# Rescheduling of statistics, filter and halo work across four engine streams of the fused pair-mix and blur kernel

A Trainium2 kernel in raw Bass, reviewed for correctness before it was run.

## The reference

~~~python
import numpy as np
import jax
import jax.numpy as jnp
def _softmax(x, axis=-1):
    return jax.nn.softmax(x, axis=axis)
def _gelu(x):
    return jax.nn.gelu(x, approximate=True)
def _silu(x):
    return jax.nn.silu(x)
def _sigmoid(x):
    return jax.nn.sigmoid(x)
def _layernorm(x, axis=-1, eps=1e-05):
    m = jnp.mean(x, axis=axis, keepdims=True)
    v = jnp.var(x, axis=axis, keepdims=True)
    return (x - m) / jnp.sqrt(v + eps)
def _scatter_add(tgt, idx, src, axis=0):
    return tgt.at[idx].add(src)
def _segment_sum(src, seg, n):
    return jax.ops.segment_sum(src, seg, n)
kernel_name = 'mk_conv_preact_d2_conv_nchw256_r4_9e6244'
def setup_inputs(seed: int=0):
    np.random.seed(seed)
    _w = jnp.asarray
    def _rec_inputs():
        import jax
        import jax.numpy as jnp
        _gk = jax.random.key(seed)
        x = -0.000125 + 0.9999 * jax.random.normal(jax.random.fold_in(_gk, 1), (2, 64, 64, 64), jnp.float32)
        return x
    x = _rec_inputs()
    def _L0_conv_setup():
        import jax, jax.numpy as jnp
        import numpy as np
        B, N, D = (2, 64, 64)
        key = jax.random.key(seed)
        ks = jax.random.split(key, 9)
        s = 1.0 / np.sqrt(D)
        return {'pair_repr': jax.random.normal(ks[0], (B, N, N, D), dtype=jnp.float32), 'Wa': jax.random.uniform(ks[1], (D, D), jnp.float32, -s, s), 'ba': jax.random.uniform(ks[2], (D,), jnp.float32, -s, s), 'Wb': jax.random.uniform(ks[3], (D, D), jnp.float32, -s, s), 'bb': jax.random.uniform(ks[4], (D,), jnp.float32, -s, s), 'Wg': jax.random.uniform(ks[5], (D, D), jnp.float32, -s, s), 'bg': jax.random.uniform(ks[6], (D,), jnp.float32, -s, s), 'Wo': jax.random.uniform(ks[7], (D, D), jnp.float32, -s, s), 'bo': jax.random.uniform(ks[8], (D,), jnp.float32, -s, s)}
    _L0_conv_all = _L0_conv_setup()
    _L0_conv_in = {k: v for k, v in _L0_conv_all.items() if k in ('Wa', 'ba', 'Wb', 'bb', 'Wg', 'bg', 'Wo', 'bo')}
    del _L0_conv_all
    def _L1_conv_setup():
        import jax, jax.numpy as jnp
        import numpy as np
        from jax import lax
        B, C, H, W = (8, 64, 32, 32)
        KS = 4
        key = jax.random.key(seed)
        x = jax.random.normal(key, (B, C, H, W), dtype=jnp.float32)
        k1 = jnp.array([1.0, 3.0, 3.0, 1.0], dtype=jnp.float32)
        k2 = jnp.outer(k1, k1)
        k2 = k2 / k2.sum() * 4.0
        filt = jnp.broadcast_to(k2[None, None, :, :], (C, 1, KS, KS)).astype(jnp.float32)
        return {'x': x, 'filt': filt}
    _L1_conv_all = _L1_conv_setup()
    _L1_conv_in = {k: v for k, v in _L1_conv_all.items() if k in ('filt',)}
    del _L1_conv_all
    return {'x': x, 'L0_conv_Wa': _L0_conv_in['Wa'], 'L0_conv_ba': _L0_conv_in['ba'], 'L0_conv_Wb': _L0_conv_in['Wb'], 'L0_conv_bb': _L0_conv_in['bb'], 'L0_conv_Wg': _L0_conv_in['Wg'], 'L0_conv_bg': _L0_conv_in['bg'], 'L0_conv_Wo': _L0_conv_in['Wo'], 'L0_conv_bo': _L0_conv_in['bo'], 'L1_conv_filt': _L1_conv_in['filt']}
def reference(x, L0_conv_Wa, L0_conv_ba, L0_conv_Wb, L0_conv_bb, L0_conv_Wg, L0_conv_bg, L0_conv_Wo, L0_conv_bo, L1_conv_filt):
    import jax
    import jax.numpy as jnp
    def _L0_conv_ref(pair_repr, Wa, ba, Wb, bb, Wg, bg, Wo, bo):
        import jax, jax.numpy as jnp
        import numpy as np
        B, N, D = (2, 64, 64)
        a = pair_repr @ Wa + ba
        b = pair_repr @ Wb + bb
        g = jax.nn.sigmoid(pair_repr @ Wg + bg)
        ab = jnp.einsum('bijk,bikl->bijl', a, b)
        return g * ab @ Wo + bo
    def _L1_conv_ref(x, filt):
        import jax, jax.numpy as jnp
        import numpy as np
        from jax import lax
        B, C, H, W = (8, 64, 32, 32)
        KS = 4
        k = filt.shape[-1]
        c = x.shape[1]
        pad = k - 2
        p0 = (pad + 1) // 2
        p1 = pad // 2
        return lax.conv_general_dilated(x, filt, window_strides=(2, 2), padding=((p0, p1 + 1), (p0, p1 + 1)), lhs_dilation=(2, 2), dimension_numbers=('NCHW', 'OIHW', 'NCHW'), feature_group_count=c)
    def _gn(v, G=32, eps=1e-05):
        B_, C_, H_, W_ = v.shape
        g = v.reshape(B_, G, C_ // G, H_, W_)
        m = jnp.mean(g, axis=(2, 3, 4), keepdims=True)
        s = jnp.var(g, axis=(2, 3, 4), keepdims=True)
        return ((g - m) / jnp.sqrt(s + eps)).reshape(v.shape)
    def _ln_c(v, eps=1e-06):
        m = jnp.mean(v, axis=1, keepdims=True)
        s = jnp.var(v, axis=1, keepdims=True)
        return (v - m) / jnp.sqrt(s + eps)
    def _ln_t(v, eps=1e-05):
        m = jnp.mean(v, axis=-1, keepdims=True)
        s = jnp.var(v, axis=-1, keepdims=True)
        return (v - m) / jnp.sqrt(s + eps)
    def _to_tokens(v):
        B_, C_, H_, W_ = v.shape
        return v.reshape(B_, C_, H_ * W_).transpose(0, 2, 1)
    def _from_tokens(t, like):
        B_, C_, H_, W_ = like.shape
        return t.transpose(0, 2, 1).reshape(B_, C_, H_, W_)
    x = x + _L0_conv_ref(_gn(x), L0_conv_Wa, L0_conv_ba, L0_conv_Wb, L0_conv_bb, L0_conv_Wg, L0_conv_bg, L0_conv_Wo, L0_conv_bo)
    x = x + _L1_conv_ref(_gn(x), L1_conv_filt)
    return x
_drawn_inputs = setup_inputs
def setup_inputs(seed=0):
    import zlib
    import numpy as np
    out = dict(_drawn_inputs(seed))
    spreads = {}
    factors = {}
    for name, (base, spread) in spreads.items():
        noise = np.random.default_rng([zlib.crc32(name.encode()), seed]).standard_normal(out[name].shape)
        drawn = base * np.exp(spread * noise) if base else spread * noise
        out[name] = jnp.asarray(drawn.astype(out[name].dtype))
    for name, factor in factors.items():
        out[name] = (out[name] * factor).astype(out[name].dtype)
    return out
~~~

## The kernel before

This version passed the check below.

~~~python
import numpy as np
import concourse.bass as bass
from concourse import mybir
from contextlib import ExitStack
WAVES = 4
ROWS = 8
CH = 4
TAPS = 16
def place():
    p = np.arange(128)
    return p // 8, p % 8
def mask_columns():
    p = np.arange(128)
    c, q = place()
    average = (c[:, None] // 2 == c[None, :] // 2) / 16.0
    above = (p[:, None] == p[None, :] + 1) & (q[None, :] != 7)
    bottom = average * (q == 7)[None, :]
    return [m.astype(np.float32) for m in (average, np.eye(128), above, bottom)]
def parameter_columns(Wa, ba, Wb, bb, Wg, bg, Wo, bo, filt):
    order = (8 * np.arange(8)[None, :] + np.arange(8)[:, None]).reshape(64)
    wa = np.concatenate([Wa[:, order]] * 2, axis=0)
    wg, wb, wo = (np.concatenate([m] * 2, axis=0) for m in (Wg, Wb, Wo))
    cols = np.tile(np.stack([ba[order], bg], axis=1), (2, 1))
    rows = np.tile(np.concatenate([bb, bo])[None, :], (128, 1))
    channel = 16 * np.arange(WAVES)[None, :] + place()[0][:, None]
    taps = filt.reshape(64, TAPS)[channel].reshape(128, WAVES * TAPS)
    return [wa, wg, wb, wo, cols, rows, taps]
def preact_pair_mix_blur(nc, x, params, out):
    fp32 = mybir.dt.float32
    ALU = mybir.AluOpType
    ACT = mybir.ActivationFunctionType
    B, C, H, D = x.shape
    UNITS = 2 * WAVES
    LAST = WAVES - 1
    EPS = 1e-5
    def slab_view(image, w, b):
        return image[b, 16 * w:16 * w + 16, :, :].rearrange("c (q r) d -> (c q) (r d)", r=ROWS)
    ctx = ExitStack()
    with ctx:
        def sb(name, shape):
            return ctx.enter_context(nc.sbuf_tensor(name, shape, fp32))
        def pb(name, shape):
            return ctx.enter_context(nc.psum_tensor(name, shape, fp32))
        def sem(name):
            return ctx.enter_context(nc.semaphore(name))
        par = sb("par", [128, params.shape[1]])
        ends = np.cumsum([0, 128, 128, 128, 128, 64, 64, 64, 64, 2, 2 * D, WAVES * TAPS]).tolist()
        average, ident, above, bottom, W_A, W_G, W_B, W_O, bcol, brow, ftap = (
            par[:, a:b] for a, b in zip(ends, ends[1:]))
        MASKS = ends[2]
        bb = brow[:, 0:D].rearrange("p (b n d) -> p b n d", b=1, n=1)
        bo = brow[:, D:2 * D].rearrange("p (n d) -> p n d", n=1)
        ftap = ftap.rearrange("p (w a b) -> p w a b", w=WAVES, a=4)
        xs = sb("xs", [128, WAVES, 2, ROWS, D])
        gn = sb("gn", [128, WAVES, ROWS, 2, D])
        xb = sb("xb", [128, WAVES, 2, ROWS, D])
        rt = sb("rt", [128, WAVES, ROWS * 128])
        at = sb("at", [128, 2, 2, CH, D])
        bsb = sb("bsb", [128, 2, 2, CH, D])
        gate = sb("gate", [128, 2, 2, 256])
        zt = sb("zt", [128, WAVES, ROWS * 128])
        x1 = sb("x1", [128, WAVES, 2, ROWS + 1, D + 1])
        x1b = sb("x1b", [128, ROWS, D])
        y = sb("y", [128, WAVES, 2, ROWS, D])
        prod = sb("prod", [128, 2, 2, ROWS, D])
        part = sb("part", [128, 2, WAVES, 2, 6])
        mv = sb("mv", [128, 2, WAVES, 2, 2])
        minus = sb("minus", [128, 2, 2, WAVES, 2])
        nmu = minus[:, :, 0, :, :]
        dev = sb("dev", [128, 2, WAVES, 2])
        square = sb("square", [128, 2, WAVES, 2])
        veps = sb("veps", [128, 2, WAVES, 2])
        rstd = sb("rstd", [128, 2, WAVES, 2])
        coef = sb("coef", [128, WAVES, 2, 5])
        terms = sb("terms", [128, WAVES, 2, 5])
        beta = coef[:, :, :, 4]
        taps = terms[:, :, 0, 0:4]
        tsum = sb("tsum", [128, WAVES])
        diag = sb("diag", [128, 4, 128])
        half = sb("half", [128, 4])
        warm = sb("warm", [128, 1])
        zeros = sb("zeros", [128, 128])
        ps_ag = pb("ps_ag", [128, 2, 512])
        ps_ab = pb("ps_ab", [128, 2, 512])
        ps_ot = pb("ps_ot", [128, 2, 512])
        ps_f = pb("ps_f", [128, 512])
        ps_s = pb("ps_s", [128, 512])
        last_acc = ps_ab[:, 1, :].rearrange("p (r d) -> p r d", d=D)
        MEANS, SQUARES, COPY = 0, 16, 24
        def below(w):
            return (ps_ot[:, 0, 0:2 * D] if w == LAST else ps_f[:, 0:2 * D]).rearrange("p (b d) -> p b d", b=2)
        masks_in, params_in = sem("masks_in"), sem("params_in")
        xs_in = [[sem(f"xs_in{w}_{b}") for b in range(2)] for w in range(WAVES)]
        stored = sem("stored")
        half_set, zeros_set = sem("half_set"), sem("zeros_set")
        dve_step, pool_step = sem("dve_step"), sem("pool_step")
        to_stat, stat_done, veps_ready = sem("to_stat"), sem("stat_done"), sem("veps_ready")
        minus_ready = sem("minus_ready")
        rstd_done, gn0_ready, gn_ready, xb_ready = sem("rstd_done"), sem("gn0_ready"), sem("gn_ready"), sem("xb_ready")
        t_done, rt_ready, rt0_dve = sem("t_done"), sem("rt_ready"), sem("rt0_dve")
        a_done, at_ready = sem("a_done"), sem("at_ready")
        b_done, bsb_ready = sem("b_done"), sem("bsb_ready")
        g_done, gate_ready = sem("g_done"), sem("gate_ready")
        ab_done, zt_ready = sem("ab_done"), sem("zt_ready")
        o_done, x1_ready = sem("o_done"), sem("x1_ready")
        taps_ready, diag_ready, nt_ready = sem("taps_ready"), sem("diag_ready"), sem("nt_ready")
        tsum_ready = sem("tsum_ready")
        pad_ready, halo_done, halo_ready = sem("pad_ready"), sem("halo_done"), sem("halo_ready")
        coef_ready, prod_ready = sem("coef_ready"), sem("prod_ready")
        base0_ready, base1_ready = sem("base0_ready"), sem("base1_ready")
        right_ready = sem("right_ready")
        add_done, y_dve = sem("add_done"), sem("y_dve")
        last_base, last_sum, last_shift = sem("last_base"), sem("last_sum"), sem("last_shift")
        block = ctx.enter_context(nc.Block())
        XJOBS = [range(0, 1), range(1, 2), range(2, 4)]
        X1JOB = len(XJOBS)
        def nth(job, step):
            return 2 * job + step + 1
        def job_of(tile, job):
            k, ws = (0, XJOBS[job]) if job < X1JOB else (1, range(job - X1JOB, job - X1JOB + 1))
            cols = tile[:, k, ws.start:ws.stop]
            return cols.rearrange("p w b -> p (w b)") if len(cols.shape) == 3 else cols.rearrange("p w b s -> p (w b) s")
        def both_of(job):
            k, ws = (0, XJOBS[job]) if job < X1JOB else (1, range(job - X1JOB, job - X1JOB + 1))
            return minus[:, k, :, ws.start:ws.stop, :].rearrange("p s w b -> p s (w b)")
        def columns(job):
            return 2 * len(XJOBS[job]) if job < X1JOB else 2
        def unit_of(wave, n):
            return wave.rearrange("p (r t n x) -> p n t r x", r=ROWS, t=2, n=2)[:, n]
        def by_row(half):
            return half.rearrange("p t (r x) -> p t r x", r=ROWS)
        def rows_of(wave, n):
            return wave.rearrange("p (i r q) -> p i r q", r=ROWS, q=8)[:, :, 4 * n:4 * n + 4, :]
        def by_image(bank):
            return bank.rearrange("p (r i q) -> p i r q", r=4, q=8)
        @block.sync
        def _(sp):
            def load(w, b):
                sp.dma_start(xs[:, w, b, :, :].rearrange("p r d -> p (r d)"),
                             slab_view(x, w, b)).then_inc(xs_in[w][b], 16)
            load(0, 0)
            load(0, 1)
            sp.dma_start(par[:, 0:MASKS], params[:, 0:MASKS]).then_inc(masks_in, 16)
            for b in range(2):
                load(1, b)
            sp.dma_start(par[:, MASKS:], params[:, MASKS:]).then_inc(params_in, 16)
            for w in range(2, WAVES):
                for b in range(2):
                    load(w, b)
            def store(w, b):
                sp.dma_start(slab_view(out, w, b),
                             y[:, w, b, :, :].rearrange("p r d -> p (r d)")).then_inc(stored, 16)
            for w in range(LAST):
                for b in range(2):
                    sp.wait_ge(add_done, 2 * w + b + 1)
                    store(w, b)
            for b in range(2):
                sp.wait_ge(y_dve, b + 1)
                store(LAST, b)
            sp.wait_ge(stored, 16 * 2 * WAVES)
        @block.gpsimd
        def _(pool):
            own_steps = [0]
            def link(ins):
                own_steps[0] += 1
                ins.then_inc(pool_step, 1)
                pool.wait_ge(pool_step, own_steps[0])
            def inverse_root(job):
                pool.wait_ge(veps_ready, job + 1)
                nc.gpsimd.tensor_tensor(job_of(rstd, job), job_of(veps, job), half[:, 0:columns(job)],
                                        ALU.pow).then_inc(rstd_done, 1)
            def filter_coefs(w):
                inverse_root(X1JOB + w)
                pool.wait_ge(rstd_done, X1JOB + w + 1)
                pool.wait_ge(nt_ready, w + 1)
                last = nc.gpsimd.tensor_tensor(
                    coef[:, w, :, :], terms[:, w, :, :],
                    rstd[:, 1, w, :].rearrange("p (b o) -> p b o", o=1).broadcast_to([128, 2, 5]), ALU.mult)
                if w < LAST:
                    link(last)
                    last = nc.gpsimd.tensor_scalar(coef[:, w, :, 0], coef[:, w, :, 0], 1.0, 1.0, ALU.add, ALU.mult)
                last.then_inc(coef_ready, 1)
            def filter_base(w):
                pool.wait_ge(coef_ready, w + 1)
                nc.gpsimd.tensor_scalar(y[:, w, 0, :, :], x1[:, w, 0, 0:ROWS, 0:D], coef[:, w, 0, 0:1], beta[:, w, 0:1],
                                        ALU.mult, ALU.add).then_inc(base0_ready, 1)
            def normalise(w):
                for b in range(2):
                    last = nc.gpsimd.tensor_scalar(gn[:, w, :, b, :], xs[:, w, b, :, :], nmu[:, 0, w, b:b + 1],
                                                   rstd[:, 0, w, b:b + 1], ALU.add, ALU.mult)
                last.then_inc(gn_ready, 1)
            def add_bo(w):
                for b in range(2):
                    pool.wait_ge(xs_in[w][b], 16)
                    nc.gpsimd.tensor_tensor(xb[:, w, b, :, :], xs[:, w, b, :, :],
                                            bo.broadcast_to([128, ROWS, D]), ALU.add).then_inc(xb_ready, 1)
            def add_product(w, b, k):
                n = 2 * w + b
                pool.wait_ge(prod_ready, 2 * n + k + 1)
                return nc.gpsimd.tensor_tensor(y[:, w, b, :, :], y[:, w, b, :, :], prod[:, n % 2, k, :, :], ALU.add)
            def add_products(w, b):
                pool.wait_ge(right_ready, 2 * w + b + 1)
                link(add_product(w, b, 0))
                add_product(w, b, 1).then_inc(add_done, 1)
            nc.gpsimd.memset(half[:], -0.5).then_inc(half_set, 1)
            pool.wait_ge(half_set, 1)
            inverse_root(0)
            pool.wait_ge(params_in, 16)
            pool.wait_ge(gn0_ready, 2)
            add_bo(0)
            inverse_root(1)
            pool.wait_ge(rstd_done, 2)
            normalise(1)
            add_bo(1)
            add_bo(2)
            inverse_root(2)
            pool.wait_ge(rstd_done, 3)
            normalise(2)
            normalise(3)
            add_bo(3)
            pool.wait_ge(taps_ready, 1)
            for k in range(4):
                last = nc.gpsimd.tensor_scalar(diag[:, k, :], ident, taps[:, LAST, k:k + 1], 0.0, ALU.mult, ALU.add)
            last.then_inc(diag_ready, 1)
            filter_coefs(0)
            filter_base(0)
            add_products(0, 0)
            add_products(0, 1)
            filter_coefs(1)
            filter_base(1)
            add_products(1, 0)
            add_products(1, 1)
            filter_coefs(2)
            filter_base(2)
            filter_coefs(LAST)
            add_products(2, 0)
            pool.wait_ge(right_ready, 6)
            add_product(2, 1, 0).then_inc(add_done, 1)
        @block.scalar
        def _(act):
            act.wait_ge(half_set, 1)
            nc.scalar.activation(warm[:], half[:, 0:1], ACT.Sigmoid)
            def transposed_out(w, n):
                act.wait_ge(t_done, 2 * w + n + 1)
                nc.scalar.activation(rows_of(rt[:, w, :], n), by_image(ps_ot[:, n, :]), ACT.Copy).then_inc(rt_ready, 1)
            def a_out(g):
                act.wait_ge(a_done, g + 1)
                if g >= 2:
                    act.wait_ge(ab_done, g - 1)
                nc.scalar.activation(at[:, g % 2, :, :, :].rearrange("p b c j -> p b (c j)"), ps_ag[:, :, 0:256],
                                     ACT.Identity, bias=bcol[:, 0:1]).then_inc(at_ready, 1)
            def gate_out(g):
                act.wait_ge(g_done, g + 1)
                if g >= 2:
                    act.wait_ge(zt_ready, g - 1)
                nc.scalar.activation(gate[:, g % 2, :, :], ps_ag[:, :, 256:512], ACT.Sigmoid, bias=bcol[:, 1:2]).then_inc(gate_ready, 1)
            def halo_row(w):
                act.wait_ge(halo_done, w + 1)
                nc.scalar.activation(x1[:, w, :, ROWS, 0:D], below(w), ACT.Copy).then_inc(halo_ready, 1)
            def mean_column(w):
                act.wait_ge(minus_ready, X1JOB + w + 1)
                act.wait_ge(tsum_ready, 1)
                nc.scalar.activation(x1[:, w, :, :, D],
                                     nmu[:, 1, w, :].rearrange("p (b r) -> p b r", r=1).broadcast_to([128, 2, ROWS + 1]),
                                     ACT.Copy, scale=-1.0).then_inc(pad_ready, 1)
                nc.scalar.activation(terms[:, w, :, 4], nmu[:, 1, w, :], ACT.Copy,
                                     scale=tsum[:, w:w + 1]).then_inc(nt_ready, 1)
            def filter_base1(w):
                act.wait_ge(coef_ready, w + 1)
                if w >= 1:
                    act.wait_ge(right_ready, 2 * w)
                nc.scalar.activation(ps_f[:].rearrange("p (r d) -> p r d", d=D), x1[:, w, 1, 0:ROWS, 0:D], ACT.Identity,
                                     bias=beta[:, w, 1:2], scale=coef[:, w, 1, 0:1]).then_inc(base1_ready, 1)
            def filter_product(w, b, k):
                n = 2 * w + b
                act.wait_ge(coef_ready, w + 1)
                act.wait_ge(halo_ready, w + 1)
                if n >= 2:
                    act.wait_ge(add_done, n - 1)
                nc.scalar.activation(prod[:, n % 2, k, :, :], x1[:, w, b, 1:ROWS + 1, k:D + k], ACT.Copy,
                                     scale=coef[:, w, b, k + 2:k + 3]).then_inc(prod_ready, 1)
            transposed_out(0, 0)
            act.wait_ge(params_in, 16)
            for b in range(2):
                last = nc.scalar.activation(terms[:, :, b, 0:4].rearrange("p w (a b) -> p w a b", b=2),
                                            ftap[:, :, 1:4:2, 1:4:2], ACT.Copy)
            last.then_inc(taps_ready, 1)
            for g in range(UNITS):
                w, n = divmod(g, 2)
                if n == 0:
                    a_out(g)
                    if w >= 2:
                        halo_row(w - 2)
                        mean_column(w - 2)
                    gate_out(g)
                    if w >= 2:
                        filter_product(w - 2, 0, 0)
                else:
                    if 1 <= w < LAST:
                        transposed_out(w + 1, 0)
                    a_out(g)
                    if w >= 2:
                        filter_product(w - 2, 0, 1)
                    if w == 0:
                        transposed_out(w + 1, 0)
                    if w < LAST:
                        transposed_out(w + 1, 1)
                    gate_out(g)
                    if w >= 2:
                        filter_base1(w - 2)
                        filter_product(w - 2, 1, 0)
                        filter_product(w - 2, 1, 1)
            halo_row(LAST - 1)
            mean_column(LAST - 1)
            act.wait_ge(x1_ready, 2 * LAST + 1)
            nc.scalar.activation(last_acc, x1[:, LAST, 0, 0:ROWS, 0:D], ACT.Copy,
                                 scale=taps[:, LAST, 0:1]).then_inc(last_base, 1)
            mean_column(LAST)
            filter_product(LAST - 1, 0, 0)
            halo_row(LAST)
            filter_product(LAST - 1, 0, 1)
            filter_base1(LAST - 1)
            act.wait_ge(nt_ready, WAVES)
            act.wait_ge(halo_ready, WAVES)
            act.wait_ge(add_done, 2 * LAST - 2)
            nc.scalar.activation(prod[:, 1, 1, :, :], x1[:, LAST, 0, 1:ROWS + 1, 0:D], ACT.Identity,
                                 bias=terms[:, LAST, 0, 4:5], scale=taps[:, LAST, 2:3]).then_inc(last_shift, 1)
            filter_product(LAST - 1, 1, 0)
            act.wait_ge(coef_ready, WAVES)
            nc.scalar.activation(x1b[:], x1[:, LAST, 1, 0:ROWS, 0:D], ACT.Identity,
                                 bias=beta[:, LAST, 1:2]).then_inc(last_base, 1)
        @block.vector
        def _(dve):
            steps = [0]
            def link(ins):
                steps[0] += 1
                ins.then_inc(dve_step, 1)
                dve.wait_ge(dve_step, steps[0])
            def x_part(w, b):
                dve.wait_ge(xs_in[w][b], 16)
                return nc.vector.bn_stats(part[:, 0, w, b, :], xs[:, w, b, :, :].rearrange("p r d -> p (r d)"))
            def x1_part(w, b):
                dve.wait_ge(x1_ready, 2 * w + b + 1)
                ins = nc.vector.bn_stats(part[:, 1, w, b, :], x1[:, w, b, 0:ROWS, 0:D])
                if b == 1:
                    link(ins)
            def aggregate(job):
                for n in range(columns(job)):
                    last = nc.vector.bn_aggr(job_of(mv, job)[:, n, :], job_of(part, job)[:, n, :])
                last.then_inc(to_stat, 1)
            def deviation(job):
                n = columns(job)
                mean = ps_s[:, MEANS:MEANS + n]
                dve.wait_ge(stat_done, nth(job, 0))
                nc.vector.tensor_scalar(both_of(job), ps_s[:, MEANS:MEANS + 16].rearrange("p (s n) -> p s n", s=2)[:, :, 0:n],
                                        -1.0, None, ALU.mult).then_inc(minus_ready, 1)
                nc.vector.tensor_tensor(job_of(dev, job), job_of(mv, job)[:, :, 0], mean, ALU.subtract)
                link(nc.vector.tensor_tensor(ps_s[:, COPY:COPY + n], job_of(mv, job)[:, :, 0], mean, ALU.subtract))
                nc.vector.tensor_tensor(job_of(square, job), job_of(dev, job), ps_s[:, COPY:COPY + n],
                                        ALU.mult).then_inc(to_stat, 1)
            def variance(job):
                n = columns(job)
                dve.wait_ge(stat_done, nth(job, 1))
                nc.vector.scalar_tensor_tensor(job_of(veps, job), ps_s[:, SQUARES:SQUARES + n], EPS, both_of(job)[:, 1, :],
                                               ALU.add, ALU.subtract).then_inc(veps_ready, 1)
            def b_out(g):
                dve.wait_ge(b_done, g + 1)
                if g >= 2:
                    dve.wait_ge(ab_done, g - 1)
                nc.vector.tensor_tensor(
                    bsb[:, g % 2, :, :, :],
                    ps_ab[:, :, 256:512].rearrange("p b (c l) -> p b c l", l=D),
                    bb.broadcast_to([128, 2, CH, D]), ALU.add).then_inc(bsb_ready, 1)
            def z_out(g):
                w, n = divmod(g, 2)
                dve.wait_ge(gate_ready, g + 1)
                dve.wait_ge(ab_done, g + 1)
                nc.vector.tensor_tensor(unit_of(zt[:, w, :], n), by_row(ps_ab[:, :, 0:256]), by_row(gate[:, g % 2, :, :]),
                                        ALU.mult).then_inc(zt_ready, 1)
            def x1_out(w, b):
                if b == 0:
                    dve.wait_ge(o_done, w + 1)
                dve.wait_ge(xb_ready, 2 * w + b + 1)
                nc.vector.tensor_tensor(x1[:, w, b, 0:ROWS, 0:D], ps_ot[:, b, :].rearrange("p (r d) -> p r d", d=D),
                                        xb[:, w, b, :, :], ALU.add).then_inc(x1_ready, 1)
            def filter_right(w, b):
                dve.wait_ge((base0_ready, base1_ready)[b], w + 1)
                dve.wait_ge(pad_ready, w + 1)
                base = (y[:, w, 0, :, :], ps_f[:].rearrange("p (r d) -> p r d", d=D))[b]
                nc.vector.scalar_tensor_tensor(y[:, w, b, :, :], x1[:, w, b, 0:ROWS, 1:D + 1], coef[:, w, b, 1:2], base,
                                               ALU.mult, ALU.add).then_inc(right_ready, 1)
            def filter_right_both(w):
                dve.wait_ge(base1_ready, w + 1)
                dve.wait_ge(halo_ready, w + 1)
                acc = ps_f[:].rearrange("p (r d) -> p r d", d=D)
                link(nc.vector.scalar_tensor_tensor(acc, x1[:, w, 1, 0:ROWS, 1:D + 1], coef[:, w, 1, 1:2], acc,
                                                    ALU.mult, ALU.add))
                nc.vector.scalar_tensor_tensor(y[:, w, 1, :, :], x1[:, w, 1, 1:ROWS + 1, 1:D + 1], coef[:, w, 1, 3:4], acc,
                                               ALU.mult, ALU.add).then_inc(right_ready, 1)
            def last_tap(k):
                row, col = k // 2, k % 2
                link(nc.vector.scalar_tensor_tensor(last_acc, x1[:, LAST, 0, row:ROWS + row, col:D + col],
                                                    taps[:, LAST, k:k + 1], last_acc, ALU.mult, ALU.add))
            nc.vector.memset(zeros[:], 0.0).then_inc(zeros_set, 1)
            for b in range(2):
                last = x_part(0, b)
            link(last)
            aggregate(0)
            deviation(0)
            variance(0)
            x_part(1, 0)
            dve.wait_ge(rstd_done, 1)
            dve.wait_ge(minus_ready, 1)
            for n in range(2):
                for b in range(2):
                    last = nc.vector.tensor_scalar(gn[:, 0, 4 * n:4 * n + 4, b, :], xs[:, 0, b, 4 * n:4 * n + 4, :],
                                                   nmu[:, 0, 0, b:b + 1], rstd[:, 0, 0, b:b + 1], ALU.add, ALU.mult)
                last.then_inc(gn0_ready, 1)
            link(x_part(1, 1))
            dve.wait_ge(t_done, 2)
            for n in range(2):
                nc.vector.tensor_copy(rows_of(rt[:, 0, :], 1)[:, 8 * n:8 * n + 8],
                                      by_image(ps_ot[:, 1, :])[:, 8 * n:8 * n + 8]).then_inc(rt0_dve, 1)
            aggregate(1)
            x_part(2, 0)
            for g in range(UNITS):
                w, n = divmod(g, 2)
                if g == 0:
                    deviation(1)
                    b_out(0)
                    variance(1)
                    x_part(2, 1)
                    z_out(0)
                elif g == 1:
                    x_part(3, 0)
                    b_out(1)
                    link(x_part(3, 1))
                    aggregate(2)
                    dve.wait_ge(params_in, 16)
                    nc.vector.tensor_reduce(tsum[:], ftap[:, :, 1:4:2, 1:4:2], mybir.AxisListType.XY,
                                            ALU.add).then_inc(tsum_ready, 1)
                    z_out(1)
                elif n == 0:
                    job = 2 if g == 2 else X1JOB + w - 2
                    deviation(job)
                    variance(job)
                    b_out(g)
                    x1_out(w - 1, 0)
                    x1_out(w - 1, 1)
                    z_out(g)
                    if w >= 2:
                        filter_right(w - 2, 0)
                else:
                    if w == 1:
                        x1_part(w - 1, 0)
                        x1_part(w - 1, 1)
                    b_out(g)
                    if w > 1:
                        x1_part(w - 1, 0)
                    if w == LAST:
                        z_out(g)
                    if w > 1:
                        x1_part(w - 1, 1)
                    aggregate(X1JOB + w - 1)
                    if w < LAST:
                        z_out(g)
                    if w >= 2:
                        filter_right(w - 2, 1)
            job = X1JOB + LAST
            x1_out(LAST, 0)
            deviation(job - 1)
            x1_out(LAST, 1)
            variance(job - 1)
            x1_part(LAST, 0)
            x1_part(LAST, 1)
            aggregate(job)
            deviation(job)
            dve.wait_ge(last_base, 1)
            dve.wait_ge(pad_ready, WAVES)
            last_tap(1)
            variance(job)
            filter_right(LAST - 1, 0)
            dve.wait_ge(halo_ready, WAVES)
            last_tap(3)
            filter_right_both(LAST - 1)
            dve.wait_ge(last_shift, 1)
            link(nc.vector.tensor_tensor(last_acc, last_acc, prod[:, 1, 1, :, :], ALU.add))
            dve.wait_ge(rstd_done, job + 1)
            nc.vector.scalar_tensor_tensor(y[:, LAST, 0, :, :], last_acc, rstd[:, 1, LAST, 0:1], x1[:, LAST, 0, 0:ROWS, 0:D],
                                           ALU.mult, ALU.add).then_inc(y_dve, 1)
            dve.wait_ge(last_base, 2)
            dve.wait_ge(last_sum, 1)
            nc.vector.scalar_tensor_tensor(y[:, LAST, 1, :, :], ps_ag[:, 0, :].rearrange("p (r d) -> p r d", d=D),
                                           rstd[:, 1, LAST, 1:2], x1b[:], ALU.mult, ALU.add).then_inc(y_dve, 1)
        @block.tensor
        def _(pe):
            def idle_products(n, bank=ps_ab[:, 0, :]):
                for _ in range(n):
                    nc.tensor.matmul(bank[:, 0:128], zeros[:], zeros[:], start=True, stop=True)
            def stat_product(job, step):
                n = columns(job)
                pe.wait_ge(to_stat, nth(job, step))
                if step == 0:
                    if job >= 1:
                        pe.wait_ge(veps_ready, job)
                    nc.tensor.matmul(ps_s[:, MEANS:MEANS + 16].rearrange("p (s n) -> p s n", s=2)[:, :, 0:n], average,
                                     job_of(mv, job).rearrange("p n s -> p s n"), start=True,
                                     stop=True).then_inc(stat_done, 1)
                else:
                    pe.wait_ge(minus_ready, job + 1)
                    nc.tensor.matmul(ps_s[:, SQUARES:SQUARES + n], average, job_of(square, job), start=True,
                                     stop=True).then_inc(stat_done, 1)
            def transposes(w, n):
                if w == 0:
                    pe.wait_ge(gn0_ready, n + 1)
                else:
                    pe.wait_ge(gn_ready, w)
                    if w >= 2:
                        pe.wait_ge(x1_ready, 2 * w - 3 + n)
                for r in range(4):
                    last = nc.tensor.matmul(
                        ps_ot[:, n, 128 * r:128 * r + 128].rearrange("p (x t q) -> p t x q", t=2, q=8),
                        gn[:, w, 4 * n + r, :, :].rearrange("p b d -> p (b d)"),
                        ident.rearrange("p (t x q) -> p t x q", t=2, q=8), start=True, stop=True, is_transpose=True)
                last.then_inc(t_done, 1)
            def unit_images(g, b, t):
                w, n = divmod(g, 2)
                return rt[64 * b:64 * b + 64, w, 512 * n:512 * n + 512].rearrange(
                    "p (c t r q) -> p t c r q", c=CH, t=2, q=8)[:, t]
            def product_a(g):
                w = g // 2
                if g < 2:
                    pe.wait_ge(rt0_dve, g + 1)
                pe.wait_ge(rt_ready, 2 * w + 1)
                if g >= 1:
                    pe.wait_ge(gate_ready, g)
                for b in range(2):
                    for t in range(2):
                        last = nc.tensor.matmul(
                            ps_ag[64 * t:64 * t + 64, b, 0:256].rearrange("p (c j) -> p c j", c=CH),
                            W_A[64 * b:64 * b + 64, :],
                            unit_images(g, b, t).rearrange("p c r q -> p c (r q)"), start=True, stop=True)
                last.then_inc(a_done, 1)
            def product_b(g):
                if g >= 1:
                    pe.wait_ge(zt_ready, g)
                for c in range(CH):
                    for b in range(2):
                        for t in range(2):
                            last = nc.tensor.matmul(
                                ps_ab[64 * t:64 * t + 64, b, 256 + 64 * c:320 + 64 * c],
                                unit_images(g, b, t)[:, c].rearrange("p r q -> p (r q)"), W_B[64 * b:64 * b + 64, :],
                                start=True, stop=True)
                last.then_inc(b_done, 1)
            def product_g(g):
                pe.wait_ge(at_ready, g + 1)
                for b in range(2):
                    for t in range(2):
                        m = 64 * (b ^ t)
                        last = nc.tensor.matmul(
                            ps_ag[m:m + 64, t, 256:512].rearrange("p (r c q) -> p c r q", r=ROWS, q=8),
                            W_G[64 * b:64 * b + 64, :], unit_images(g, b, t), start=True, stop=True)
                last.then_inc(g_done, 1)
            def product_ab(g):
                pe.wait_ge(at_ready, g + 1)
                pe.wait_ge(bsb_ready, g + 1)
                for c in range(CH):
                    for b in range(2):
                        for t in range(2):
                            m, k = 64 * (b ^ t), slice(64 * t, 64 * t + 64)
                            last = nc.tensor.matmul(
                                ps_ab[m:m + 64, t, 0:256].rearrange("p (r c q) -> p c r q", r=ROWS, q=8)[:, c],
                                bsb[k, g % 2, b, c, :],
                                at[k, g % 2, b, c, :].rearrange("p (r q) -> p r q", q=8), start=True, stop=True)
                last.then_inc(ab_done, 1)
            def product_o(w):
                pe.wait_ge(zt_ready, 2 * w + 2)
                if w == LAST:
                    pe.wait_ge(x1_ready, 2 * LAST)
                else:
                    pe.wait_ge(rt_ready, 2 * w + 3)
                for r in range(ROWS):
                    for h in range(2):
                        for t in range(2):
                            last = nc.tensor.matmul(
                                ps_ot[64 * t:64 * t + 64, h ^ t, 64 * r:64 * r + 64],
                                zt[64 * h:64 * h + 64, w, 128 * r + 64 * t:128 * r + 64 * t + 64],
                                W_O[64 * h:64 * h + 64, :], start=True, stop=True)
                last.then_inc(o_done, 1)
            def halo(w):
                pe.wait_ge(x1_ready, 2 * w + 2)
                pe.wait_ge(to_stat, nth(X1JOB + w, 0))
                if 1 <= w < LAST:
                    pe.wait_ge(right_ready, 2 * w)
                mean = mv[:, 1, w, :, 0].rearrange("p (b d) -> p b d", d=1).broadcast_to([128, 2, D])
                nc.tensor.matmul(below(w), above, x1[:, w, :, 0, 0:D], start=True, stop=False)
                nc.tensor.matmul(below(w), bottom, mean, start=False, stop=True).then_inc(halo_done, 1)
            def last_product(k):
                row, col = k // 2, k % 2
                return nc.tensor.matmul(ps_ag[:, 0, :].rearrange("p (r d) -> p r d", d=D), diag[:, k, :],
                                        x1[:, LAST, 1, row:ROWS + row, col:D + col], start=(k == 0), stop=(k == 3))
            pe.wait_ge(zeros_set, 1)
            idle_products(10)
            pe.wait_ge(masks_in, 16)
            stat_product(0, 0)
            idle_products(2)
            stat_product(0, 1)
            idle_products(7)
            transposes(0, 0)
            transposes(0, 1)
            idle_products(4)
            pe.wait_ge(params_in, 16)
            for g in range(UNITS):
                w, n = divmod(g, 2)
                if g == 0:
                    product_a(g)
                    stat_product(1, 0)
                    product_b(g)
                    stat_product(1, 1)
                elif n == 0:
                    job = 2 if g == 2 else X1JOB + w - 2
                    product_a(g)
                    stat_product(job, 0)
                    if w >= 2:
                        halo(w - 2)
                    product_b(g)
                    stat_product(job, 1)
                    product_o(w - 1)
                elif g == 1 or w == LAST:
                    product_a(g)
                    product_b(g)
                    if g == 1:
                        transposes(w + 1, 0)
                        transposes(w + 1, 1)
                else:
                    transposes(w + 1, 0)
                    product_a(g)
                    product_b(g)
                    transposes(w + 1, 1)
                product_g(g)
                product_ab(g)
            idle_products(2, ps_ot[:, 0, :])
            product_o(LAST)
            stat_product(X1JOB + LAST - 1, 0)
            halo(LAST - 1)
            stat_product(X1JOB + LAST - 1, 1)
            idle_products(4)
            pe.wait_ge(diag_ready, 1)
            pe.wait_ge(gate_ready, UNITS)
            pe.wait_ge(x1_ready, 2 * WAVES)
            last_product(0)
            stat_product(X1JOB + LAST, 0)
            halo(LAST)
            stat_product(X1JOB + LAST, 1)
            pe.wait_ge(pad_ready, WAVES)
            last_product(1)
            pe.wait_ge(halo_ready, WAVES)
            last_product(2)
            last_product(3).then_inc(last_sum, 1)
def kernel(x, L0_conv_Wa, L0_conv_ba, L0_conv_Wb, L0_conv_bb, L0_conv_Wg, L0_conv_bg, L0_conv_Wo, L0_conv_bo,
           L1_conv_filt):
    import concourse.bacc as _bacc
    from concourse.bass_utils import run_bass_kernel_spmd as _run
    given = [np.asarray(a) for a in (L0_conv_Wa, L0_conv_ba, L0_conv_Wb, L0_conv_bb, L0_conv_Wg, L0_conv_bg,
                                     L0_conv_Wo, L0_conv_bo, L1_conv_filt)]
    arrays = {
        "x": np.ascontiguousarray(x),
        "params": np.ascontiguousarray(np.concatenate(mask_columns() + parameter_columns(*given), axis=1)),
    }
    nc = _bacc.Bacc("TRN2", target_bir_lowering=False, num_devices=1)
    args = [nc.dram_tensor(n, a.shape, mybir.dt.from_np(a.dtype), kind="ExternalInput").ap()
            for n, a in arrays.items()]
    out = nc.dram_tensor("out", arrays["x"].shape, mybir.dt.float32, kind="ExternalOutput").ap()
    preact_pair_mix_blur(nc, *args, out)
    return _run(nc, [arrays], core_ids=[0]).results[0]["out"]
~~~

## The change

The change shortens the critical path by moving each wave's group-norm statistics earlier and spreading the blur filter's work over the pair-mix units. The tensor stream issues the statistic products right after the products they can hide behind, and for jobs 2 and 4 the vector stream takes deviation and variance in the same unit as the aggregate. The scalar stream writes the mean column before the halo row and computes the second image's base and the first products sooner. The Pool stream interleaves coefficient computation with product additions so that the next wave's coefficients come out earlier.

~~~diff
--- before.py
+++ after.py
@@ -211,30 +211,32 @@
             inverse_root(1)
             pool.wait_ge(rstd_done, 2)
             normalise(1)
             add_bo(1)
-            add_bo(2)
             inverse_root(2)
             pool.wait_ge(rstd_done, 3)
             normalise(2)
             normalise(3)
+            add_bo(2)
             add_bo(3)
             pool.wait_ge(taps_ready, 1)
             for k in range(4):
                 last = nc.gpsimd.tensor_scalar(diag[:, k, :], ident, taps[:, LAST, k:k + 1], 0.0, ALU.mult, ALU.add)
             last.then_inc(diag_ready, 1)
             filter_coefs(0)
             filter_base(0)
             add_products(0, 0)
-            add_products(0, 1)
             filter_coefs(1)
             filter_base(1)
+            add_products(0, 1)
             add_products(1, 0)
-            add_products(1, 1)
+            pool.wait_ge(right_ready, 4)
+            link(add_product(1, 1, 0))
             filter_coefs(2)
             filter_base(2)
+            add_product(1, 1, 1).then_inc(add_done, 1)
+            add_products(2, 0)
             filter_coefs(LAST)
-            add_products(2, 0)
             pool.wait_ge(right_ready, 6)
             add_product(2, 1, 0).then_inc(add_done, 1)
         @block.scalar
         def _(act):
@@ -266,8 +268,9 @@
                 nc.scalar.activation(terms[:, w, :, 4], nmu[:, 1, w, :], ACT.Copy,
                                      scale=tsum[:, w:w + 1]).then_inc(nt_ready, 1)
             def filter_base1(w):
                 act.wait_ge(coef_ready, w + 1)
+                act.wait_ge(halo_ready, w + 1)
                 if w >= 1:
                     act.wait_ge(right_ready, 2 * w)
                 nc.scalar.activation(ps_f[:].rearrange("p (r d) -> p r d", d=D), x1[:, w, 1, 0:ROWS, 0:D], ACT.Identity,
                                      bias=beta[:, w, 1:2], scale=coef[:, w, 1, 0:1]).then_inc(base1_ready, 1)
@@ -289,38 +292,38 @@
                 w, n = divmod(g, 2)
                 if n == 0:
                     a_out(g)
                     if w >= 2:
+                        mean_column(w - 2)
                         halo_row(w - 2)
-                        mean_column(w - 2)
+                        filter_base1(w - 2)
+                        filter_product(w - 2, 0, 0)
                     gate_out(g)
                     if w >= 2:
-                        filter_product(w - 2, 0, 0)
+                        filter_product(w - 2, 0, 1)
                 else:
                     if 1 <= w < LAST:
                         transposed_out(w + 1, 0)
                     a_out(g)
                     if w >= 2:
-                        filter_product(w - 2, 0, 1)
+                        filter_product(w - 2, 1, 0)
                     if w == 0:
                         transposed_out(w + 1, 0)
                     if w < LAST:
                         transposed_out(w + 1, 1)
                     gate_out(g)
                     if w >= 2:
-                        filter_base1(w - 2)
-                        filter_product(w - 2, 1, 0)
                         filter_product(w - 2, 1, 1)
+            mean_column(LAST - 1)
             halo_row(LAST - 1)
-            mean_column(LAST - 1)
             act.wait_ge(x1_ready, 2 * LAST + 1)
             nc.scalar.activation(last_acc, x1[:, LAST, 0, 0:ROWS, 0:D], ACT.Copy,
                                  scale=taps[:, LAST, 0:1]).then_inc(last_base, 1)
+            filter_product(LAST - 1, 0, 0)
             mean_column(LAST)
-            filter_product(LAST - 1, 0, 0)
-            halo_row(LAST)
             filter_product(LAST - 1, 0, 1)
             filter_base1(LAST - 1)
+            halo_row(LAST)
             act.wait_ge(nt_ready, WAVES)
             act.wait_ge(halo_ready, WAVES)
             act.wait_ge(add_done, 2 * LAST - 2)
             nc.scalar.activation(prod[:, 1, 1, :, :], x1[:, LAST, 0, 1:ROWS + 1, 0:D], ACT.Identity,
@@ -435,52 +438,53 @@
                     x_part(3, 0)
                     b_out(1)
                     link(x_part(3, 1))
                     aggregate(2)
+                    deviation(2)
+                    z_out(1)
+                    variance(2)
                     dve.wait_ge(params_in, 16)
                     nc.vector.tensor_reduce(tsum[:], ftap[:, :, 1:4:2, 1:4:2], mybir.AxisListType.XY,
                                             ALU.add).then_inc(tsum_ready, 1)
-                    z_out(1)
                 elif n == 0:
-                    job = 2 if g == 2 else X1JOB + w - 2
-                    deviation(job)
-                    variance(job)
                     b_out(g)
+                    if w >= 2:
+                        filter_right(w - 2, 0)
                     x1_out(w - 1, 0)
                     x1_out(w - 1, 1)
                     z_out(g)
-                    if w >= 2:
-                        filter_right(w - 2, 0)
+                    x1_part(w - 1, 0)
+                    if w == 1:
+                        x1_part(w - 1, 1)
+                        aggregate(X1JOB)
                 else:
-                    if w == 1:
-                        x1_part(w - 1, 0)
-                        x1_part(w - 1, 1)
                     b_out(g)
                     if w > 1:
-                        x1_part(w - 1, 0)
+                        x1_part(w - 1, 1)
+                        aggregate(X1JOB + w - 1)
+                    if w < LAST:
+                        deviation(X1JOB + w - 1)
+                    z_out(g)
                     if w == LAST:
-                        z_out(g)
-                    if w > 1:
-                        x1_part(w - 1, 1)
-                    aggregate(X1JOB + w - 1)
-                    if w < LAST:
-                        z_out(g)
-                    if w >= 2:
+                        filter_right(w - 2, 1)
+                        deviation(X1JOB + w - 1)
+                    else:
+                        variance(X1JOB + w - 1)
+                    if w == 2:
                         filter_right(w - 2, 1)
             job = X1JOB + LAST
             x1_out(LAST, 0)
-            deviation(job - 1)
             x1_out(LAST, 1)
             variance(job - 1)
             x1_part(LAST, 0)
             x1_part(LAST, 1)
             aggregate(job)
+            filter_right(LAST - 1, 0)
             deviation(job)
             dve.wait_ge(last_base, 1)
             dve.wait_ge(pad_ready, WAVES)
             last_tap(1)
             variance(job)
-            filter_right(LAST - 1, 0)
             dve.wait_ge(halo_ready, WAVES)
             last_tap(3)
             filter_right_both(LAST - 1)
             dve.wait_ge(last_shift, 1)
@@ -617,15 +621,16 @@
                     stat_product(1, 0)
                     product_b(g)
                     stat_product(1, 1)
                 elif n == 0:
-                    job = 2 if g == 2 else X1JOB + w - 2
                     product_a(g)
-                    stat_product(job, 0)
-                    if w >= 2:
-                        halo(w - 2)
+                    if w == 2:
+                        halo(0)
+                    elif w == LAST:
+                        stat_product(X1JOB + 1, 1)
                     product_b(g)
-                    stat_product(job, 1)
+                    if w == LAST:
+                        halo(1)
                     product_o(w - 1)
                 elif g == 1 or w == LAST:
                     product_a(g)
                     product_b(g)
@@ -637,14 +642,23 @@
                     product_a(g)
                     product_b(g)
                     transposes(w + 1, 1)
                 product_g(g)
+                if g == 1:
+                    stat_product(2, 0)
+                elif g == 3:
+                    stat_product(X1JOB, 0)
                 product_ab(g)
-            idle_products(2, ps_ot[:, 0, :])
+                if g == 1:
+                    stat_product(2, 1)
+                elif g == 3:
+                    stat_product(X1JOB, 1)
+                elif n == 1:
+                    stat_product(X1JOB + w - 1, 0)
+            idle_products(1, ps_ot[:, 0, :])
             product_o(LAST)
-            stat_product(X1JOB + LAST - 1, 0)
+            stat_product(X1JOB + LAST - 1, 1)
             halo(LAST - 1)
-            stat_product(X1JOB + LAST - 1, 1)
             idle_products(4)
             pe.wait_ge(diag_ready, 1)
             pe.wait_ge(gate_ready, UNITS)
             pe.wait_ge(x1_ready, 2 * WAVES)
~~~

## The check

The check is the build for the chip, then a run in the instruction-level simulator with its race detector on. The run must end, and the outputs must be finite and agree with the reference within bounds. The ways it can end:

A. it passes
B. a data race: two accesses to the same memory (SBUF, PSUM or DRAM) that nothing orders, a PSUM bank conflict among them
C. a semaphore race: a wait that different increments can meet, or an increment or clear that is not ordered with a wait and can change what the wait sees
D. deadlock or hang: instructions wait on each other for ever, whether the build finds the cycle, the simulator stops, or the run times out
E. NaN or inf turns up in an output or on the way
F. wrong values: finite, but they differ from the reference by more than the check allows
G. a read of memory that was never written or still holds another tile's data, or an access out of bounds
H. the build refuses the kernel: no space, an operand or instruction that the hardware rules do not allow, or a check of the builder such as low-precision accumulation
I. the chip stops the program with an error

## The review, before the run

The arithmetic is untouched; apart from one added wait and one dropped idle product, only the order inside the engines' streams moves. The risks are therefore cyclic waits, counts that no longer name the event they stood for, and orderings that used to follow from program order.

**Statistic chain (`ps_s`).** DVE still emits `aggregate`/`deviation` strictly as jobs 0 to 6, so `to_stat` runs 1 to 14. PE issues (2,0),(2,1) in g=1, (3,0),(3,1) in g=3, (4,0) at the end of g=5, (4,1) in g=6, (5,0) at the end of g=7, then (5,1),(6,0),(6,1). `stat_done` is 1 to 14 in the same order, matching `nth`. `pe.wait_ge(veps_ready, job)` keeps a new job out of the bank until the previous `variance` has read it. `minus_ready` and `veps_ready` each reach 7 in order.

**Cycles.**
- In g=5, `deviation(4)` precedes `z_out(5)` and needs `stat_done` 9. PE gives that after `product_ab(5)`, which needs `bsb_ready` 6 from the earlier `b_out(5)`.
- `variance(4)` needs (4,1) behind `product_a(6)`, which needs `rt_ready` 7 and `gate_ready` 6. ACT reaches both with `coef_ready` and `halo_ready` at 1.
- In g=4, ACT now runs `filter_base1(0)` before `gate_out(4)`. It needs `coef_ready` 1, hence `veps_ready` 4 (DVE g=3) and `nt_ready` 1 (just issued by `mean_column(0)`). `halo(0)` follows `product_a(4)`.
- In g=6, `filter_right(1,0)` needs `filter_base(1)`, which needs `nt_ready` 2 from `mean_column(1)`. That follows `a_out(6)` and does not depend on DVE g=6.
- In the tail, `filter_right(2,0)` precedes `deviation(6)`. Pool reaches `filter_base(2)` with `right_ready` 4, `prod_ready` 7, `veps_ready` 6 and `nt_ready` 3, all issued earlier.
- ACT's `mean_column(LAST)` then gets `minus_ready` 7. `add_done` 4 comes before Pool's wait for `prod_ready` 10.

No cycle found.

**`ps_f`.** The order is halo write, `halo_row` read, `filter_base1` write, `filter_right(w,1)` read. The new `act.wait_ge(halo_ready, w + 1)` in `filter_base1` orders the overwrite after the halo read, now that no earlier `filter_product` supplies that wait. `halo(w)` waits `right_ready >= 2*w`: 2 for w=1 and 4 for w=2, exactly after `filter_right(w-1,1)`.

**`ps_ot`.** `transposes(w,n)` waits `x1_ready >= 2w-3+n`. The idle product on bank 0 follows `product_b(7)`, whose `zt_ready` 7 comes after both `x1_out(2, …)` on DVE. `halo(LAST)` waits `x1_ready` 8.

**`ps_ab`, `ps_ag`.** `last_acc` is written after `x1_ready` 7, which is behind `z_out(7)`. The idle products use the other bank. `last_product` waits `gate_ready` 8.

**`prod` and `y`.** `add_done` still increments in unit order 0 to 5. The split unit 3 increments only after its second `add_product`, and `link` orders its first. `filter_product` for n=4 waits 3 and for n=5 waits 4. `last_shift` writes `prod[:,1,1]` after 4. The stores use the same counts.

**Right-hand taps.** `right_ready` order is (0,0),(0,1),(1,0),(1,1),(2,0),(2,1).

**`x1` halo and pad: least trust.** `mean_column(w)` now runs before `halo_row(w)`, so it may overlap PE's `halo(w)`. It writes column `D`; `halo` reads row 0, columns `0:D`, so the bytes are disjoint. The old tail already left this pair unordered for `LAST`. `filter_right(w,0)` may overlap `halo_row(w)`: it reads elements 1 to 519 of image 0, while the halo row starts at 520. Products with k=1 read column `D` after `halo_ready`, which now follows `mean_column` on ACT.

**Other.** `x1_part(w,0)` and `(w,1)` both precede `aggregate`, and the second is linked. `xb_ready` stays in wave order with `add_bo(2)` moved. Every `filter_product`, `filter_right`, `x1_part` and `stat_product` is issued once. The removed `job` variable has no remaining use before its reassignment. PSUM remains at eight banks.

Chances: A 88%, B 5%, C 1%, D 3%, E 0.5%, F 1%, G 0.5%, H 0.5%, I 0.5%.

Forecast: A

## The result

The version passed the check. It also gave the right result on a Trainium2 chip.

## An earlier try

An earlier version of this change failed with a data race:

~~~text
RaceCondition: Single-core race (core 0)
WRITE(ps_f) without proper synchronization with prior op READ(ps_f) which is Activation instruction #20, but this WRITE is only synchronized with Activation instructions through #19.
Prior Instruction I-230 : ACT Activation wait:S[halo_done]>=1 out=[dt.float32@x1_set+520:[[4680, 128], [585, 2], [1, 64]]] in=[dt.float32@ps_f_set:[[512, 128], [1, 128]], 0, 1, 0] func=ActivationFunctionType.Copy  update:S[halo_ready]++1
Current Instruction I-232 : ACT Activation wait:S[coef_ready]>=1 out=[dt.float32@ps_f_set:[[512, 128], [1, 512]]] in=[dt.float32@x1_set+585:[[4680, 128], [65, 8], [1, 64]], dt.float32@coef_set+9:[[40, 128], [5, 1]], dt.float32@coef_set+5:[[40, 128], [1, 1]], 0] func=ActivationFunctionType.Identity  update:S[base1_ready]++1
~~~

From that version to this one:

~~~diff
--- before.py
+++ after.py
@@ -269,6 +269,7 @@
                                      scale=tsum[:, w:w + 1]).then_inc(nt_ready, 1)
             def filter_base1(w):
                 act.wait_ge(coef_ready, w + 1)
+                act.wait_ge(halo_ready, w + 1)
                 if w >= 1:
                     act.wait_ge(right_ready, 2 * w)
                 nc.scalar.activation(ps_f[:].rearrange("p (r d) -> p r d", d=D), x1[:, w, 1, 0:ROWS, 0:D], ACT.Identity,
~~~

## Which parts matter

Each of these was run through the same check:

- the change without its part at lines 215 to 220 (from `add_bo(2)`) of the kernel before: passed the check
- the change without its part at lines 228 to 297 (from `add_products(0, 1)`) of the kernel before: read memory that it had not written, or went out of bounds ("RuntimeError: Attempt to read data for sbuf tensor prod (id: 18) accessed memory that's uninitialized")
- the change without its part at lines 303 to 323 (from `filter_product(w - 2, 0, 1)`) of the kernel before: failed with a data race ("RaceCondition: Single-core race (core 0) / WRITE(prod) without proper synchronization with prior op READ(prod) which is Pool instruction #33, but this WRITE is only synchronized with Pool instructions through #31. / Prior Instruction I-134 :  PL TensorTensor wait:S[prod_ready]>=2 out=[dt.float32@y_set:[[4096, 128], [1, 512]]] in=[dt.float32@y_set:[[4096, 128], [1, 512]], dt.float32@prod_set+512:[[2048, 128], [1, 512]]] op=AluOpType.add  update:S[add_done]++1")

## Why

The version passed, and the earlier try shows one place where the reordering had failed.

**`ps_f`.** For waves 0 and 1 the bank goes through four steps. `halo(w)` writes its first 128 columns, `halo_row(w)` reads them, `filter_base1(w)` overwrites all 512, and `filter_right(w, 1)` reads the result. The middle two steps run on the same engine, and program order did not satisfy the race detector.

Counting activations up to wave 0's halo in the new order:
- one warm-up, one `transposed_out`, two tap copies;
- two in g=0, four in g=1, two in g=2, four in g=3;
- `a_out(4)` as #17, `mean_column(0)` as #18 and #19, `halo_row(0)` as #20.

The report of the earlier try agrees. The halo read is #20 and the write is covered only through #19. Activation #19 is the `terms` write that raises `nt_ready`. Pool waits for it before raising `coef_ready`, and ACT waits for that.

The old order had at least two covers. `filter_product(w - 2, 0, 0)`, with its `halo_ready` wait, came before `filter_base1`. In addition, `halo_row` came before `mean_column`, so the `nt_ready` route also covered the halo read. The reordering removed both. The added line `act.wait_ge(halo_ready, w + 1)` restores the order, and it alone separates the failing try from the passing version. In the tail, `filter_product(LAST - 1, 0, 0)` already supplies that wait for wave 2.

**`prod`.** A count on `prod_ready` names a buffer only while ACT emits the products in unit order, each exactly once. The two partial reverts that failed break this rule in opposite ways.

- With the part from line 228 left out, the even branch goes back to emitting only product (0,0), while the new odd branch emits (1,0) and (1,1). `filter_product(0, 0, 1)` is then missing. Pool's second addition waits for `prod_ready` 2, which `filter_product(0, 1, 0)` supplies, so it would read the unwritten `prod[:, 0, 1]`. The uninitialised `prod` read fits this.
- With the part from line 303 left out, product (0,1) is emitted in both branches. The repeated write has n = 0, so `if n >= 2` skips the `add_done` wait. The reported reader waits on `prod_ready` ≥ 2 and reads `prod_set+512`, which is `prod[:, 0, 1]`.

The split additions of unit 3 stay safe because `add_done` rises only at the second, and the products of units 2 and 3 wait for 1 and 2, those of units 4 and 5 for 3 and 4.

**`halo(1)` on PE.** It waits for `right_ready` 2. DVE raises that with `filter_right(0, 1)` at the end of g=5, after `variance(4)`, which waits for `stat_done` 10. PE now emits `stat_product(X1JOB + 1, 1)` before `product_b(6)` and `halo(1)`, so the value arrives. Had `halo(1)` stayed ahead of that product, PE would wait on DVE while DVE waited on a later PE instruction. Not run.

**`ps_s`.** `stat_done` and `to_stat` run 1 to 14 in job order on both engines. `pe.wait_ge(veps_ready, job)` keeps the next job out of the bank until the previous `variance` has read it.

**`x1`.** `mean_column` writes column 64. `halo_row` writes from element 520, and `filter_right(w, 0)` reads up to 519. The report prints `x1_set+520` and the image stride 585.

**Left open.** Leaving out the `add_bo(2)` move still passed, so that part is not needed to pass this check. The other two partial reverts mix two halves of one move. They do not test any other single wait, and no run shows how much time the change saves.

## On a chip

The version also gave the right result on a Trainium2 chip. The Trainium skill's PSUM page says that two engines in the same bank and quadrant at once raise an error or corrupt data, and that this depends on how their streams overlap, so one good run says little about rare timings. For this kernel, protection rests on the semaphore waits and the choice of banks in the code; no repeated chip run is shown.

## The review in hindsight

The forecast of A was right. The deciding step was the `ps_f` paragraph, which saw that the new `act.wait_ge(halo_ready, w + 1)` orders the overwrite after the halo read "now that no earlier `filter_product` supplies that wait". The earlier try failed at exactly that pair of instructions.

Two points went unsaid. The paragraph named only one of the covers the old order had. Swapping `mean_column` and `halo_row` also took the halo read out of the `nt_ready` to `coef_ready` route, as "through #19" in the report shows. And the cycle check did not name `halo(1)`, although its line on `variance(4)` placed (4,1) behind `product_a(6)`. Its `right_ready` 2 comes after `variance(4)` on DVE, so it is safe only because `stat_product(X1JOB + 1, 1)` is emitted before it. The place given least trust, `x1`, was sound by its byte ranges; `ps_f` was the place that had failed.

## What to carry to other kernels

When instructions on one engine are reordered, list for each moved write the waits it used to inherit from instructions ahead of it, including routes through another engine, and check which ones the move drops. Program order on one engine did not count as an ordering for the write after a read of `ps_f`; a wait on the reader's own semaphore did. Where a cumulative count stands for a particular buffer, check that each producer is emitted once and in the order the consumers count. Two of the partial reverts here failed, one with a missing producer and one with a repeated one.
